# A change to a kernel

A Trainium2 kernel in raw Bass. Each change is traced through the code before it is run; then its result is given, and at the end why.

## The inputs

From the reference program:

~~~python
kernel_name = 'mk_gnn_preln_d1_gnn_r8_5a9f36'
_drawn_inputs = setup_inputs
def setup_inputs(seed: int=0):
    np.random.seed(seed)
    _w = jnp.asarray
    def _rec_inputs():
        import jax
        import jax.numpy as jnp
        _gk = jax.random.key(seed)
        x = -0.000202 + 1 * jax.random.normal(jax.random.fold_in(_gk, 1), (6250, 64), jnp.float32)
        src = jax.random.randint(jax.random.fold_in(_gk, 2), (200000,), 0, 6250, jnp.int32)
        dst = jax.random.randint(jax.random.fold_in(_gk, 3), (200000,), 0, 6250, jnp.int32)
        _o = jnp.argsort(dst, stable=True)
        src = src[_o]
        dst = dst[_o]
        return (x, src, dst)
    x, src, dst = _rec_inputs()
    def _L0_gnn_setup():
        import jax, jax.numpy as jnp
        import numpy as np
        N_NODES = 12500
        N_EDGES = 200000
        D = 64
        def _ngcf_conv(x, W1, W2, src, dst, n_nodes):
            ones = jnp.ones(src.shape[0], dtype=x.dtype)
            deg_out = jnp.clip(jax.ops.segment_sum(ones, src, num_segments=n_nodes), 1.0)
            deg_in = jnp.clip(jax.ops.segment_sum(ones, dst, num_segments=n_nodes), 1.0)
            norm = jax.lax.rsqrt(deg_out[src] * deg_in[dst])
            h_src = x[src]
            h_dst = x[dst]
            msg = (h_src @ W1 + h_src * h_dst @ W2) * norm[:, None]
            agg = jax.ops.segment_sum(msg, dst, num_segments=n_nodes)
            return x @ W1 + agg
        key = jax.random.key(seed)
        ks = jax.random.split(key, 8)
        s = 1.0 / np.sqrt(D)
        return {'x': jax.random.normal(ks[0], (N_NODES, D), dtype=jnp.float32), 'edge_src': jax.random.randint(ks[1], (N_EDGES,), 0, N_NODES, dtype=jnp.int32), 'edge_dst': jax.random.randint(ks[2], (N_EDGES,), 0, N_NODES, dtype=jnp.int32), 'W1_1': jax.random.normal(ks[3], (D, D), dtype=jnp.float32) * s, 'W2_1': jax.random.normal(ks[4], (D, D), dtype=jnp.float32) * s, 'W1_2': jax.random.normal(ks[5], (D, D), dtype=jnp.float32) * s, 'W2_2': jax.random.normal(ks[6], (D, D), dtype=jnp.float32) * s}
    _L0_gnn_all = _L0_gnn_setup()
    _L0_gnn_in = {k: v for k, v in _L0_gnn_all.items() if k in ('W1_1', 'W2_1', 'W1_2', 'W2_2')}
    del _L0_gnn_all
    return {'x': x, 'src': src, 'dst': dst, 'L0_gnn_W1_1': _L0_gnn_in['W1_1'], 'L0_gnn_W2_1': _L0_gnn_in['W2_1'], 'L0_gnn_W1_2': _L0_gnn_in['W1_2'], 'L0_gnn_W2_2': _L0_gnn_in['W2_2']}
def setup_inputs(seed=0):
    import zlib
    import numpy as np
    out = dict(_drawn_inputs(seed))
    spreads = {}
    factors = {}
    for name, (base, spread) in spreads.items():
        noise = np.random.default_rng([zlib.crc32(name.encode()), seed]).standard_normal(out[name].shape)
        drawn = base * np.exp(spread * noise) if base else spread * noise
        out[name] = jnp.asarray(drawn.astype(out[name].dtype))
    for name, factor in factors.items():
        out[name] = (out[name] * factor).astype(out[name].dtype)
    return out
~~~

## The kernel

This version passes the check below. Parts that the changes do not touch are left out, as marked.

~~~python
from contextlib import ExitStack
import concourse.bass as bass
from concourse import mybir
from concourse.alu_op_type import AluOpType as ALU
FP32 = mybir.dt.float32
BF16 = mybir.dt.bfloat16
FP16 = mybir.dt.float16
FP8 = mybir.dt.float8e4
FP8E5 = mybir.dt.float8e5
I32 = mybir.dt.int32
U32 = mybir.dt.uint32
I16 = mybir.dt.int16
U16 = mybir.dt.uint16
ACT = mybir.ActivationFunctionType
AX = mybir.AxisListType
NODES, D, EDGES = 6250, 64, 200000
P, Q = 125, 50
BLOCKS = 49
WORDS = 16
PERWORD = 8
GROUPS = BLOCKS * WORDS
TILES, ROWS = 7, 112
PER_TILE = BLOCKS // TILES
SPAN = 384
STEPS = SPAN // 128
# ... lines 26 to 28 left out
SROWS = EDGES // ROWLEN
SAMPLES = ROWLEN // GRAIN
LASTBEGIN = (EDGES - SPAN) // GRAIN
LOS_RING = 3
HOT_RING = 4
SAVED_RING = 2
EARLY_TILES = 4
EPS = 1e-5
UNIT = 2.0 ** -9
# ... lines 38 to 40 left out
SC0 = 2.0 ** 12
PITCH = 130
PIECE = 7
HALF = 8 * (Q - 1)
COLS = HALF + Q - 1
UNITS = 2 * BLOCKS
USTEPS = BSTEPS // 2
# ... lines 48 to 52 left out
EARLY = 26
LATE = 40
class Kit:
    pass
class Chain:
    def __init__(self, eng, sem):
        self.eng, self.sem, self.n = eng, sem, 0
    def __call__(self, ins):
        self.n += 1
        ins.then_inc(self.sem, 1)
# ... lines 63 to 66 left out
def node_rows(dram, s, b0, b1):
    rows = 32
    if b1 == BLOCKS and b0 == BLOCKS - 1:
        rows = len(range(128 * b0 + s, NODES, 4))
    return bass.AP(dram.tensor, dram.offset + (128 * b0 + s) * D, [[4 * D, rows], [128 * D, b1 - b0], [1, D]]), rows
def gnn(nc, x, src, dst, w1_1, w2_1, w1_2, w2_2, out):
    weights = (w1_1, w2_1, w1_2, w2_2)
    with ExitStack() as ctx:
        flag = ctx.enter_context(nc.sbuf_tensor("flag", [1, 1], I32))
# ... lines 76 to 81 left out
def fast_path(nc, c, x, src, dst, weights, out, flag):
    def sb(name, shape, dt):
        return c.enter_context(nc.sbuf_tensor(name, shape, dt))
    def ps(name, shape, dt=FP32):
        return c.enter_context(nc.psum_tensor(name, shape, dt))
    def sem(name):
        return c.enter_context(nc.semaphore(name))
    stab = nc.dram_tensor("samples", [SROWS, SAMPLES], I32, kind="Internal").ap()
    rtab = nc.dram_tensor("rows_table", [ROWS, 3, SPAN], FP16, kind="Internal").ap()
# ... lines 91 to 93 left out
    words = sb("words", [128, BLOCKS, Q, WORDS], U16)
    x_sb = sb("x_sb", [128, BLOCKS, D], FP32)
    h = sb("h", [128, BLOCKS, D], FP32)
    late = sb("late", [128, BLOCKS * PITCH], FP16)
    los = sb("los", [128, LOS_RING, BSTEPS, 128], BF16)
    hots = sb("hots", [128, HOT_RING, USTEPS, Q - 1], FP16)
# ... lines 100 to 115 stand in the diff
    group0 = sb("group0", [ROWS, TILES], FP32)
    offset = sb("offset", [ROWS, TILES], FP32)
    before = sb("before", [ROWS, TILES], FP32)
    begin = sb("begin", [ROWS, TILES], FP32)
    begin_i = sb("begin_i", [ROWS, TILES], U32)
# ... lines 121 to 127 left out
    stats = sb("stats", [128, BLOCKS, 6], FP32)
# ... lines 129 to 134 left out
    power = sb("power", [128, 1], FP32)
    scale1 = sb("scale1", [128, 1], FP32)
    unscale1 = sb("unscale1", [128, 1], FP32)
# ... lines 138 to 150 stand in the diff
        at = t * 4 * SPAN if t < EARLY_TILES else (BLOCKS - 9 + 2 * (t - EARLY_TILES)) * Q * WORDS
        home = late if t < EARLY_TILES else flat_words
        fine.append(home[0:ROWS, at:at + 4 * SPAN].bitcast(I32).rearrange("p (k e) -> p k e", k=2))
    parts1 = late[:].rearrange("p (q c) -> p q c", c=PITCH)
    los_flat = los[:].rearrange("p a s c -> p (a s c)")
    los_1, los_2 = los_flat[:, BSTEPS * 128:2 * BSTEPS * 128], los_flat[:, 2 * BSTEPS * 128:]
    dst_i = los_2[0:SROWS, 0:2 * ROWLEN].bitcast(I32)
    later = los_2[0:SROWS, 2 * ROWLEN:2 * ROWLEN + GROUPS]
    first = los_2[0:SROWS, 2 * ROWLEN + GROUPS:2 * ROWLEN + 3 * GROUPS].bitcast(FP32)
    window = los_1[0:ROWS, 0:2 * TILES * SAMPLES].bitcast(I32).rearrange("p (t e) -> p t e", t=TILES)
    samples = los_1[0:SROWS, 2 * TILES * SAMPLES:2 * (TILES + 1) * SAMPLES].bitcast(I32)
    junk = los_1[0:ROWS, 2 * (TILES + 1) * SAMPLES:(3 * TILES + 2) * SAMPLES].rearrange("p (t e) -> p t e", t=TILES)
    words_late = flat_words[:, (BLOCKS - 3) * Q * WORDS:].bitcast(FP32)
    wabs = words_late[:, 448:512]
    norms = words_late[:, 512:640]
    of_v = words_late[0:96, 640:640 + 3 * (Q - 1)].rearrange("p (k v) -> p k v", k=3)
    parts0 = los_flat[:, 0:BLOCKS * PITCH].bitcast(FP16).rearrange("p (q c) -> p q c", c=PITCH)
# ... lines 168 to 175 stand in the diff
    work_f = work[:].bitcast(FP32)
    s_hi = [work_f[:, i * D:(i + 1) * D] for i in range(2)]
    s_sum = [work_f[:, (2 + i) * D:(3 + i) * D] for i in range(2)]
    g1 = [work_f[:, (4 + i) * D:(5 + i) * D] for i in range(2)]
    pair = [work_f[:, (6 + 2 * i) * D:(8 + 2 * i) * D].rearrange("p (k f) -> p k f", k=2) for i in range(2)]
    pair_t = [work_f[:, (10 + 2 * i) * D:(12 + 2 * i) * D] for i in range(2)]
    slab = [ps(f"slab{i}", [128, 512]) for i in range(2)]
    diff = [ps(f"diff{i}", [128, 2, 512]) for i in range(2)]
    turn_t = ps("turn_t", [128, 512])
    iota_bank = ps("iota_bank", [128, 512])
    bound_ps = turn_t[:, 3 * 128:3 * 128 + D]
# ... lines 187 to 193 stand in the diff
    dst_in = sem("dst_in")
    consts = sem("consts")
    samples_ready = sem("samples_ready")
# ... lines 197 to 217 left out
    words_copied = sem("words_copied")
    hist_added = sem("hist_added")
    turned = sem("turned")
    keys_ready = sem("keys_ready")
    los_ready = sem("los_ready")
    slab_ready = sem("slab_ready")
    slab_saved = sem("slab_saved")
# ... lines 225 to 232 left out
    pool_steps = sem("pool_steps")
    stats_ready = sem("stats_ready")
    normed = sem("normed")
# ... lines 236 to 241 stand in the diff
    tile_ready = sem("tile_ready")
    acc_ready = sem("acc_ready")
    hi_saved = sem("hi_saved")
    s_ready = sem("s_ready")
    clip_ready = sem("clip_ready")
    root_ready = sem("root_ready")
# ... lines 248 to 251 left out
    z_used = sem("z_used")
    g1_ready = sem("g1_ready")
    hi1_ready = sem("hi1_ready")
# ... lines 255 to 259 left out
    POSITIONS = 2 * BLOCKS
    BEGIN = {t: UPT * (t - 1) - 8 for t in range(2, TILES)}
    DECODE = {u0 + after: (t, step) for t, u0 in BEGIN.items() for step, after in enumerate((0, 1, 2, 8, 9))}
# ... lines 263 to 267 left out
    STATS, PER_BLOCK = 11, 5
    MOMENTS = {38: 0, 39: 1, 40: 2}
# ... lines 270 to 275 stand in the diff
    def pairs_of(u):
        return (STEPS * (u + 1) + 1) // 2
    def pairs_beside(u):
        first = 3 * (u // 2) + 4
        return [m for m in ((first, first + 1) if u % 2 == 0 else (first + 2,)) if m < UNITS * STEPS // 2]
    with nc.Block() as block:
        @block.sync
        def _(sp):
# ... lines 284 to 294 left out
            for layer in range(2):
                for k in range(2):
                    sp.dma_start(wt[k * D:(k + 1) * D, layer], weights[2 * layer + k]).then_inc(w_in, 16)
            sp.wait_ge(stack_zeroed, 1)
            sp.wait_ge(rows_ready, 1)
            for j in range(PER_TILE):
                for k in range(3):
                    sp.dma_start(stack[32 * k:32 * k + 16, 0, j], rows[16 * j:16 * j + 16, k]).then_inc(first_in[j], 16)
            for t in range(1, TILES):
                sp.wait_ge(rows_ready, t + 1)
                sp.dma_start(rtab, rows[:]).then_inc(rows_out, 16)
# ... lines 306 to 321 left out
        def _(pool):
            nc.gpsimd.iota(first, [[PERWORD, GROUPS]], base=0, channel_multiplier=0,
                           allow_small_or_imprecise_dtypes=True).then_inc(consts, 1)
            nc.gpsimd.iota(group0[:], [[PERWORD * ROWS, TILES]], base=0, channel_multiplier=PERWORD,
# ... lines 326 to 331 left out
            nc.gpsimd.iota(word_no[:], [[1, WORDS]], base=0, channel_multiplier=0,
                           allow_small_or_imprecise_dtypes=True).then_inc(consts, 1)
            nc.gpsimd.memset(identb[:], 0.0).then_inc(consts, 1)
            nc.gpsimd.memset(ident[:], 0.0).then_inc(consts, 1)
# ... lines 336 to 342 stand in the diff
            def find_window(t):
                nc.gpsimd.indirect_dma_start(
                    out=window[:, t, :], out_offset=None, in_=stab,
                    in_offset=bass.IndirectOffsetOnAxis(ap=row_i[:, t:t + 1], axis=0)).then_inc(
                        window_in[min(t, 1)], 16)
            def fetch(t, k):
                nc.gpsimd.indirect_dma_start(
                    out=fine[t][:, k], out_offset=None, in_=(src_rows, dst_rows)[k],
# ... lines 351 to 360 stand in the diff
            p = Chain(pool, pool_steps)
            def decode(t, step):
                sources, targets = fine[t][:, 0], fine[t][:, 1]
                if step == 0:
                    pool.wait_ge(fine_in[t], 32)
                    pool.wait_ge(rows_ready, t)
                    p(nc.gpsimd.tensor_scalar(q_i, sources, -63.5, 1.0 / 128, ALU.add, ALU.mult))
                elif step == 1:
                    p(nc.gpsimd.tensor_scalar(q_rows[:], q_i, -float(MID), 1.0, ALU.add, ALU.mult))
                elif step == 2:
                    nc.gpsimd.tensor_scalar(place, targets, offset[:, t:t + 1], 2048.0, ALU.add,
                                            ALU.mult).then_inc(place_ready, 1)
                elif step == 3:
                    pool.wait_ge(exact_ready, t - 1)
                    p(nc.gpsimd.tensor_tensor(out=rows[:, 1], in0=q_rows[:], in1=rows[:, 0], op=ALU.mult))
                else:
                    nc.gpsimd.tensor_tensor(out=rows[:, 2], in0=q_rows[:], in1=rows[:, 1],
                                            op=ALU.mult).then_inc(rows_ready, 1)
            def moments(n):
                mean_e, mean_o = stats[:, :, 1], stats[:, :, 4]
                if n == 0:
                    pool.wait_ge(stats_ready, BLOCKS)
                    p(nc.gpsimd.tensor_tensor(out=neg_mean[:], in0=mean_e, in1=mean_o, op=ALU.add))
                    p(nc.gpsimd.tensor_tensor(out=spread[:, 0], in0=mean_e, in1=mean_o, op=ALU.subtract))
# ... lines 385 to 387 left out
                else:
                    p(nc.gpsimd.tensor_tensor(out=spread[:, 1], in0=stats[:, :, 2], in1=stats[:, :, 5], op=ALU.add))
                    p(nc.gpsimd.tensor_scalar(spread[:, 0], spread[:, 0], D / 4.0, 0.0, ALU.mult, ALU.add))
                    nc.gpsimd.tensor_tensor(out=var[:], in0=spread[:, 0], in1=spread[:, 1],
                                            op=ALU.add).then_inc(var_ready, 1)
            def apply_norm(step, i):
                qs = slice(i * PIECE, (i + 1) * PIECE)
# ... lines 395 to 433 left out
        def _(dve):
# ... lines 435 to 468 left out
            def decode_early(t):
# ... lines 470 to 476 left out
                nc.vector.scalar_tensor_tensor(p_rows[:], q_i, -128.0, sources, ALU.mult, ALU.add).then_inc(p_saved, 1)
# ... lines 478 to 482 left out
            def weigh(t):
                dve.wait_ge(place_ready, t - 1)
                dve.wait_ge(turned, t)
                nc.vector.scalar_tensor_tensor(p_rows[:], q_i, -128.0, fine[t][:, 0], ALU.mult, ALU.add).then_inc(p_saved, 1)
                dve.wait_ge(rows_out, 16 * (t - 1))
                nc.vector.scalar_tensor_tensor(rows[:, 0].bitcast(U16), place, 8 * 2048.0, place, ALU.is_le,
                                               ALU.mult).then_inc(exact_ready, 1)
            def low_hots(b):
                steps = slice(b * BSTEPS, (b + 1) * BSTEPS)
                dve.wait_ge(keys_ready, b // PER_TILE + 1)
                if b >= LOS_RING:
                    dve.wait_ge(slab_ready, 2 * (b - LOS_RING + 1))
                key = keys[:, steps, :].unsqueeze(2).to_broadcast([128, BSTEPS, 64, 2])
                val = (iota_ps.rearrange("e (v t) -> e v t", t=2).unsqueeze(1)
                       .to_broadcast([128, BSTEPS, 64, 2]))
                nc.vector.tensor_tensor(out=los[:, b % LOS_RING].rearrange("e s (v t) -> e s v t", t=2),
                                        in0=key, in1=val, op=ALU.is_equal).then_inc(los_ready, 1)
            def norm_stats(b):
                if b == STATS:
                    dve.wait_ge(x_in, 16 * 8)
                for q in range(PER_BLOCK * (b - STATS), min(PER_BLOCK * (b - STATS + 1), BLOCKS)):
                    if q >= 0:
                        nc.vector.bn_stats(stats[:, q], x_sb[:, q]).then_inc(stats_ready, 1)
# ... lines 506 to 508 left out
            def second_scale():
                dve.wait_ge(bound_ready, 1)
                nc.vector.tensor_reduce(out=bound[:], in_=bound_ps, axis=AX.X, op=ALU.max).then_inc(bound_read, 1)
                dve.wait_ge(bound_read, 1)
                v(nc.vector.tensor_scalar(bound[:], bound[:], 2.0 ** -60, None, ALU.max))
                v(nc.vector.tensor_scalar(power[:].bitcast(I32), bound[:].bitcast(I32), 0x7F800000, None,
                                          ALU.bitwise_and))
                v(nc.vector.tensor_scalar(scale1[:].bitcast(I32), power[:].bitcast(I32), -1.0, float(254 << 23),
                                          ALU.mult, ALU.add))
# ... lines 518 to 529 stand in the diff
                        ins = nc.vector.tensor_scalar(to, packed, 2 * s, 0x03030303, ALU.logical_shift_right,
                                                      ALU.bitwise_and)
                ins.then_inc(tile_ready, 1)
            find_begin(0, 1)
            decode_early(0)
            for b in range(BLOCKS):
# ... lines 536 to 540 left out
                if b in WEIGH_BESIDE:
                    weigh(WEIGH_BESIDE[b])
                if b == FIRST_SCALE:
                    first_scale()
                if b == SECOND_SCALE:
                    second_scale()
                norm_stats(b)
# ... lines 548 to 585 stand in the diff
                dve.wait_ge(hi_saved, n + 1)
                if n < BLOCKS:
                    dve.wait_ge(root_ready, n + 1)
# ... lines 589 to 595 stand in the diff
                                            ALU.max).then_inc(clip_ready, 1)
                dve.wait_ge(s_ready, n + 1)
                nc.vector.tensor_tensor(out=pair[a][:, 1], in0=s_sum[a], in1=h[:, b], op=ALU.mult)
                if n < BLOCKS:
                    dve.wait_ge(clip_ready, n + 1)
                nc.vector.scalar_tensor_tensor(pair[a][:, 0], h[:, b], root[:, b:b + 1], s_sum[a],
                                               ALU.mult, ALU.add).then_inc(pair_ready, 1)
                if n < BLOCKS:
                    v(nc.vector.reciprocal(rdi[:, b:b + 1], root[:, b:b + 1]))
                    v(nc.vector.tensor_tensor(out=rdi_sc1[:, b:b + 1], in0=rdi[:, b:b + 1], in1=rdo_sc1[:, b:b + 1],
                                              op=ALU.mult))
            def finish(n):
                b, a = n % BLOCKS, n % 2
                dve.wait_ge(z_ready, n + 1)
                if n < BLOCKS:
                    if n >= 2:
                        dve.wait_ge(hi1_ready, n - 1)
                    nc.vector.tensor_scalar(g1[a], turn_z[a][:, 0:D], rdi_sc1[:, b:b + 1], 0.0,
                                            ALU.mult, ALU.max).then_inc(g1_ready, 1)
                    dve.wait_ge(hi1_ready, n + 1)
                    nc.vector.tensor_tensor(out=parts1[:, b, D:2 * D], in0=g1[a], in1=parts1[:, b, 0:D],
                                            op=ALU.subtract).then_inc(parts1_ready, 1)
# ... lines 618 to 626 stand in the diff
                                            op=ALU.add).then_inc(totals_ready, 1)
                if n == BLOCKS + 4:
                    dve.wait_ge(totals_summed, 1)
                    v(nc.vector.tensor_scalar(checks[:], sum_ps[0:1, 0:2], float(EDGES), None, ALU.is_equal))
                    v(nc.vector.tensor_tensor(out=flag[:], in0=checks[:, 0:1], in1=checks[:, 1:2], op=ALU.mult))
                if n < POSITIONS:
# ... lines 633 to 640 stand in the diff
            for t in range(TILES):
                ins = nc.tensor.matmul(row_ps[0:ROWS, t:t + 1], later[:, t * ROWS:(t + 1) * ROWS], onesb[0:SROWS],
                                       start=True, stop=True)
            ins.then_inc(rows_counted, 1)
            def turn(t):
# ... lines 646 to 650 left out
                for j in range(STEPS):
                    ins = nc.tensor.matmul(turn_t[:, j * ROWS:(j + 1) * ROWS], p_rows[:, j * 128:(j + 1) * 128],
                                           identb[0:ROWS, 0:ROWS], start=True, stop=True)
                ins.then_inc(turned, 1)
            def weigh_hots(m):
                if m >= 2:
                    pe.wait_ge(weights_ready, m - 1)
                for bank, (u, k) in enumerate(slots(m)):
# ... lines 659 to 664 left out
                    ins = nc.tensor.matmul(diff[m % 2][:, bank, 0:HALF],
                                           stack[0:80, t % 2, j, k * 128:(k + 1) * 128],
                                           select[0:80, i * HALF:(i + 1) * HALF], start=True, stop=True)
                ins.then_inc(diff_ready, 1)
            def products(u):
                if u >= 2:
                    pe.wait_ge(slab_saved, u - 1)
                pe.wait_ge(weights_ready, pairs_of(u))
                pe.wait_ge(los_ready, u // 2 + 1)
                mine = slab[u % 2][:]
                for step in range(USTEPS):
                    group = step // STEPS
                    to = bass.AP(mine.tensor, mine.offset, [mine.ap[0], [(group + 1) * BLOCKS, 2], [1, BLOCKS]])
                    pairs = hots[:, u % HOT_RING, step].bitcast(FP8E5).rearrange("e (v k) -> e k v", k=2)
                    ins = nc.tensor.matmul(to, los[:, u // 2 % LOS_RING, u % 2 * USTEPS + step], pairs,
                                           start=(step == 0), stop=(step == USTEPS - 1), skip_group_check=True)
                ins.then_inc(slab_ready, 1)
# ... lines 682 to 686 left out
            for u in range(UNITS):
# ... lines 688 to 694 left out
                if u == BOUND:
                    pe.wait_ge(wabs_ready, 1)
                    pe.wait_ge(consts, 14)
# ... lines 698 to 704 stand in the diff
                if n >= 2:
                    pe.wait_ge(t_saved, n - 1)
                nc.tensor.transpose(t_ps[a][:, 0:128], pair[a].rearrange("p k f -> p (k f)"),
                                    ident[:]).then_inc(t_ready, 1)
            def weigh(n):
                a = n % 2
                pe.wait_ge(t_saved, n + 1)
                if n >= 2:
                    if n - 2 < BLOCKS:
                        pe.wait_ge(z_used, n - 1)
                    else:
                        pe.wait_ge(y_ready, n - 1 - BLOCKS)
# ... lines 717 to 741 stand in the diff
                                         stop=True).then_inc(totals_summed, 1)
                ins.then_inc(acc_ready, 1)
            turn_pair(POSITIONS - 1)
            weigh(POSITIONS - 1)
        @block.scalar
        def _(act):
            def save_keys(t):
                act.wait_ge(turned, t + 1)
                to = keys[:, t * ROWS * STEPS:(t + 1) * ROWS * STEPS, :].rearrange("e (i j) d -> e j i d", j=STEPS)
                nc.scalar.activation(to, turn_t[:, 0:STEPS * ROWS].rearrange("e (j i) -> e j i", j=STEPS)
                                     .unsqueeze(3).to_broadcast([128, STEPS, ROWS, 2]), ACT.Copy).then_inc(keys_ready, 1)
            def save_weights(m):
                act.wait_ge(diff_ready, m + 1)
                (u, k), (u1, k1) = slots(m)
                if u1 >= HOT_RING:
                    act.wait_ge(slab_ready, u1 - HOT_RING + 1)
                to = hots[:, u % HOT_RING, k]
                step = ((u1 - u) * USTEPS + k1 - k) * BLOCKS
                nc.scalar.activation(bass.AP(to.tensor, to.offset, [to.ap[0], [step, 2], [STEPS * BLOCKS, 8], [1, BLOCKS]]),
                                     diff[m % 2][:, :, 0:HALF].rearrange("p i (g v) -> p i g v", v=BLOCKS),
                                     ACT.Relu, scale=BOTH / EDGE_UNIT).then_inc(weights_ready, 1)
            def save_words(u):
                act.wait_ge(slab_ready, u + 1)
                if u // 2 >= SAVED_RING:
                    act.wait_ge(words_copied, u // 2 - SAVED_RING + 1)
                    act.wait_ge(hist_added, u // 2 - SAVED_RING + 2)
                nc.scalar.activation(saved[:, u // 2 % SAVED_RING, u % 2], slab[u % 2][:, 0:COLS], ACT.Copy,
                                     bias=MAGIC).then_inc(slab_saved, 1)
# ... lines 770 to 772 left out
            for u in range(UNITS):
# ... lines 774 to 776 left out
                    save_keys(KEYS_AFTER[u])
                if u == STD_AFTER:
                    act.wait_ge(var_ready, 1)
# ... lines 780 to 792 stand in the diff
            def save_t(n):
                act.wait_ge(t_ready, n + 1)
# ... lines 795 to 824 stand in the diff
        return c.enter_context(nc.sbuf_tensor(name, shape, dt))
    def ps(name, shape, c=c, dt=FP32):
        return c.enter_context(nc.psum_tensor(name, shape, dt))
    def sem(name, c=c):
        return c.enter_context(nc.semaphore(name))
    kit.sb, kit.ps, kit.sem = sb, ps, sem
# ... lines 831 to 838 left out
    kit.rdo = sb("e_rdo", [128, Q], FP32)
    kit.rdi = sb("e_rdi", [128, Q], FP32)
    h, wt, ident = kit.h, kit.wt, kit.ident
    with ExitStack() as c1:
# ... lines 843 to 852 left out
        with nc.Block() as block:
# ... lines 854 to 866 left out
            def _(dve):
# ... lines 868 to 872 left out
                nc.vector.tensor_tensor(out=h[0:P], in0=h[0:P], in1=mean[:].unsqueeze(2).to_broadcast([P, Q, D]),
                                        op=ALU.add).then_inc(centred, 1)
                dve.wait_ge(squared, 1)
                v(nc.vector.tensor_reduce(out=var[:], in_=sq[:], axis=AX.X, op=ALU.add))
                nc.vector.tensor_scalar(var[:], var[:], 1.0 / D, EPS, ALU.mult, ALU.add).then_inc(var_ready, 1)
# ... lines 878 to 885 left out
            def _(act):
# ... lines 887 to 889 left out
                nc.scalar.activation(var[:], var[:], ACT.Sqrt).then_inc(std_ready, 1)
    return kit
def general_path(nc, kit):
    x_v, out_v, src, dst = kit.x_v, kit.out_v, kit.src, kit.dst
    sb, ps, sem, tally = kit.sb, kit.ps, kit.sem, kit.tally
    ident, ones, wt, h, rdo, rdi = kit.ident, kit.ones, kit.wt, kit.h, kit.rdo, kit.rdi
    TILES = EDGES // P
    gtab = nc.dram_tensor("g_table", [NODES, D], FP32, kind="Internal").ap()
    stab = nc.dram_tensor("s_table", [NODES + P, D], FP32, kind="Internal").ap()
    with ExitStack() as c:
# ... lines 900 to 914 left out
        rows = sb("e_rows", [P, D], FP32, c)
        sums = sb("e_sums", [P, D], FP32, c)
# ... lines 917 to 936 left out
        def scatter(name, to, gather):
            with ExitStack() as c1:
# ... lines 939 to 950 left out
                with nc.Block() as block:
                    @block.sync
                    def _(sp):
# ... lines 954 to 958 left out
                        with sp.Fori(0, TILES) as t:
# ... lines 960 to 962 left out
                            sp.dma_start(to_row[:], to.rearrange("(t p) -> t p", p=P)[bass.ds(t, 1), :]
                                         .to_broadcast([P, P])).then_inc(indices, 16)
# ... lines 965 to 972 left out
                    def _(pool):
                        pool.wait_ge(tables, 32 if gather else 16)
                        pool.sem_inc(tile_free, 1)
                        with pool.Fori(0, TILES) as t:
                            if gather:
                                wait_alone(pool, indices, t * PER_TILE + PER_TILE, tally)
                                nc.gpsimd.indirect_dma_start(
                                    out=rows[:], out_offset=None, in_=gtab,
                                    in_offset=bass.IndirectOffsetOnAxis(ap=from_i[:], axis=0)).then_inc(gathered, 16)
                            wait_alone(pool, put_ready, t + 1, tally)
                            wait_alone(pool, sums_ready, t + 1, tally)
                            nc.gpsimd.indirect_dma_start(
                                out=stab, out_offset=bass.IndirectOffsetOnAxis(ap=put[:], axis=0), in_=sums[:],
                                in_offset=None, compute_op=ALU.add).then_inc(scattered, 16)
# ... lines 987 to 989 left out
                    def _(dve):
                        with dve.Fori(0, TILES) as t:
# ... lines 992 to 1002 left out
                            nc.vector.tensor_tensor(out=gap[:], in0=spare[:], in1=to_f[:],
                                                    op=ALU.subtract).then_inc(index_steps, 1)
                            wait_alone(dve, index_steps, t * 4 + 4, tally)
                            nc.vector.scalar_tensor_tensor(put[:], gap[:], repeats[:], to_f[:], ALU.mult,
                                                           ALU.add).then_inc(put_ready, 1)
                            wait_alone(dve, added, t + 1, tally)
                            nc.vector.tensor_copy(sums[:], sums_ps[:, 0:D]).then_inc(sums_ready, 1)
# ... lines 1010 to 1029 left out
        for n, (to, r) in enumerate(((src, rdo), (dst, rdi))):
            scatter(f"e_deg{n}", to, False)
            with nc.Block() as block:
                @block.vector
                def _(dve):
                    nc.vector.tensor_scalar(r[0:P], s[:, :, 0], 1.0, None, ALU.max).then_inc(clipped, 1)
                    dve.wait_ge(rooted, n + 1)
                    nc.vector.reciprocal(r[0:P], r[0:P]).then_inc(inverted, 1)
                    dve.wait_ge(inverted, n + 1)
                @block.scalar
                def _(act):
                    act.wait_ge(clipped, n + 1)
                    nc.scalar.activation(r[0:P], r[0:P], ACT.Sqrt).then_inc(rooted, 1)
        for layer in range(2):
            with nc.Block() as block:
                @block.vector
                def _(dve):
                    nc.vector.tensor_tensor(out=g[:], in0=h[0:P], in1=rdo[0:P].unsqueeze(2).to_broadcast([P, Q, D]),
                                            op=ALU.mult).then_inc(made, 1)
                    dve.wait_ge(made, layer + 1)
            scatter(f"e_s{layer}", dst, True)
            with ExitStack() as c1:
                x_in = sem(f"e_x_in{layer}", c1) if layer == 1 else None
                y_ready = sem(f"e_y_ready{layer}", c1) if layer == 1 else None
                y_out = sem(f"e_y_out{layer}", c1) if layer == 1 else None
                with nc.Block() as block:
                    @block.vector
                    def _(dve):
                        with dve.Fori(0, Q) as q:
# ... lines 1059 to 1063 left out
                            wait_alone(dve, z_ready, q + layer * Q + 1, tally)
# ... lines 1065 to 1067 left out
                            wait_alone(dve, zt_ready, q + layer * Q + 1, tally)
                            nc.vector.tensor_tensor(out=zo[:], in0=z_ps[:, 0:D], in1=zt[:],
                                                    op=ALU.add).then_inc(zo_ready, 1)
                            wait_alone(dve, zo_ready, q + layer * Q + 1, tally)
                            nc.vector.tensor_scalar(h[0:P, col], zo[:].unsqueeze(1), 0.0 if layer == 0 else -3.4e38,
                                                    None, ALU.max).then_inc(h_ready, 1)
                            wait_alone(dve, h_ready, q + layer * Q + 1, tally)
                        if layer == 1:
                            dve.wait_ge(x_in, 16)
                            nc.vector.tensor_tensor(out=h[0:P], in0=h[0:P], in1=g[:], op=ALU.add).then_inc(y_ready, 1)
                    @block.tensor
                    def _(pe):
                        with pe.Fori(0, Q) as q:
                            wait_alone(pe, tri_ready, q + layer * Q + 1, tally)
# ... lines 1082 to 1084 left out
                            wait_alone(pe, tri_t_ready, q + layer * Q + 1, tally)
# ... lines 1086 to 1091 left out
                    def _(act):
                        with act.Fori(0, Q) as q:
                            wait_alone(act, turned, q + layer * Q + 1, tally)
                            nc.scalar.activation(tri_t[:], tri_ps[:, 0:3 * P].rearrange("f (k p) -> f k p", k=3),
                                                 ACT.Copy).then_inc(tri_t_ready, 1)
# ... lines 1097 to 1122 left out
~~~

## The check

Each version is built for the chip and then run in the instruction-level simulator with its race detector on. The run must end, and the outputs must be finite and agree with the reference within bounds. A version can fail by a data race, a semaphore race, a deadlock, NaN or inf, wrong values, a read of memory that it has not written, or a refusal by the build. The simulator fills memory that was never written with NaN and refuses most reads of bytes that still belong to an earlier tile. The race detector takes semaphore waits and drains, with what follows from them, as order. Queue order serves between TensorE's matmuls and transposes, except in the row-tile case below; on another engine it does not order a compute instruction's write after an earlier compute instruction's read, whatever the distance. It also counts as data races, when nothing orders them, two engines on one PSUM bank and 32-partition quadrant, reads included; two matmuls from different row tiles of one tiling mode into one bank and quadrant; and two Pool instructions in which different Q7 cores both read or both write the same 16 partitions, the cores being counted from each operand's start partition. A wait on an engine's compute instruction covers its earlier compute instructions. Most reads of SBUF or PSUM bytes last written under another tensor's name are refused, padding included.

## Change 1, to the kernel above

~~~diff
--- before.py
+++ after.py
@@ -100,16 +100,12 @@
     saved = sb("saved", [128, SAVED_RING, 2, COLS], FP32)
     mixed = sb("mixed", [128, KEYLEN + STACKLEN], BF16)
     work = sb("work", [128, 4 * SPAN], I32)
-    p_rows = sb("p_rows_sb", [ROWS, SPAN], BF16)
-    q_rows = sb("q_rows", [ROWS, SPAN], FP16)
-    rows = sb("rows", [ROWS, 3, SPAN], FP16)
-    select = sb("select", [96, WORDS * (Q - 1)], FP16)
+    early = sb("early", [128, 2 * Q * 32], FP16)
     part_i = sb("part_i", [96, 1], I32)
     part_f = sb("part_f", [96, 1], FP32)
     word_no = sb("word_no", [96, WORDS], FP32)
     mask = sb("mask", [96, WORDS], FP32)
     hist = sb("hist", [128, 2, Q - 1], I32)
-    degrees = sb("degrees", [128, Q - 1], I32)
     last = sb("last", [SROWS, 1], FP32)
     row_f = sb("row_f", [ROWS, TILES], FP32)
     row_i = sb("row_i", [ROWS, TILES], U32)
@@ -138,13 +134,14 @@
     rdo = sb("rdo", [128, BLOCKS], FP32)
     rdo_sc0 = sb("rdo_sc0", [128, BLOCKS], FP32)
     rdo_sc1 = sb("rdo_sc1", [128, BLOCKS], FP32)
-    deg_in = sb("deg_in", [128, BLOCKS], FP32)
-    root_in = sb("root_in", [128, BLOCKS], FP32)
-    root = sb("root", [128, BLOCKS], FP32)
-    rdi = sb("rdi", [128, BLOCKS], FP32)
-    rdi_sc1 = sb("rdi_sc1", [128, BLOCKS], FP32)
     totals = sb("totals", [128, 2], FP32)
     checks = sb("checks", [1, 2], FP32)
+    rows = early[0:ROWS, 0:3 * SPAN].rearrange("p (k e) -> p k e", k=3)
+    p_rows = early[0:ROWS, 3 * SPAN:4 * SPAN].bitcast(BF16)
+    q_rows = early[0:ROWS, 4 * SPAN:5 * SPAN]
+    select = early[0:96, 5 * SPAN:5 * SPAN + WORDS * (Q - 1)]
+    of_stats = stats[:].rearrange("p b s -> p (b s)")
+    deg_in, root_in, root, rdi, rdi_sc1, degrees = [of_stats[:, i * BLOCKS:(i + 1) * BLOCKS] for i in range(6)]
     flat_words = words[:].rearrange("p b q w -> p (b q w)")
     fine = []
     for t in range(TILES):
@@ -168,8 +165,9 @@
     scaled = los_flat[:, 128 * 64:128 * 64 + 2 * BLOCKS * D].bitcast(FP32).rearrange("p (q f) -> p q f", f=D)
     keys = mixed[:, 0:KEYLEN].rearrange("p (s t) -> p s t", t=2)
     stack = mixed[:, KEYLEN:KEYLEN + STACKLEN].bitcast(FP16).rearrange("p (a j e) -> p a j e", a=2, j=PER_TILE)
-    tiles = mixed[:, 0:Q * 128].bitcast(FP8).rearrange("p (a q c) -> p a q c", a=2, c=128)
-    tile_words = mixed[:, 0:Q * 128].bitcast(I32).rearrange("p (a q c) -> p a q c", a=2, c=32)
+    tile_homes = [mixed[:, i * Q * 64:(i + 1) * Q * 64] for i in range(2)] + [early[:]]
+    tiles = [home.bitcast(FP8).rearrange("p (q c) -> p q c", c=128) for home in tile_homes]
+    tile_words = [home.bitcast(I32).rearrange("p (q c) -> p q c", c=32) for home in tile_homes]
     q_i = work[0:ROWS, 0:SPAN]
     p_i = work[0:ROWS, SPAN:2 * SPAN]
     place = work[0:ROWS, 2 * SPAN:3 * SPAN].bitcast(FP32)
@@ -187,7 +185,7 @@
     row_ps = diff[1][:, 1, 0:TILES]
     iota_pairs = iota_bank[:, 0:64]
     iota_ps = iota_pairs.bitcast(BF16)
-    acc = [diff[0][:, i] for i in range(2)]
+    acc = [diff[0][:, 0], diff[0][:, 1], iota_bank]
     turn_z = [diff[1][:, i] for i in range(2)]
     t_ps = [turn_t, slab[0]]
     sum_ps = slab[1]
@@ -236,6 +234,8 @@
     h_ready = sem("h_ready")
     deg_ready = sem("deg_ready")
     deg_rooted = sem("deg_rooted")
+    deg_summed = sem("deg_summed")
+    rdo_ready = sem("rdo_ready")
     scaled_ready = sem("scaled_ready")
     hi0_ready = sem("hi0_ready")
     parts0_ready = sem("parts0_ready")
@@ -270,6 +270,10 @@
     STD_AFTER, STD_BESIDE = 42, 25
     APPLY = 51
     NORM = {APPLY + 3 * i: (i % 2, i // 2) for i in range(2 * (BLOCKS // PIECE))}
+    PIECES = ((0, 3), (3, 7), (7, 14), (14, 21), (21, 28), (28, 35), (35, 42), (42, 49))
+    TOGETHER = 3
+    TURNS = {3: {20: 0}, 4: {9: 1, 26: 2}, 5: {9: 3, 26: 4}}
+    WEIGHS = {3: {40: 0}, 4: {18: 1, 40: 2}, 5: {18: 3, 40: 4}}
     STORES = ((0, 16), (16, 32), (32, 42), (42, 48), (48, 49))
     def slots(m):
         return [((2 * m + i) // STEPS, (2 * m + i) % STEPS) for i in range(2)]
@@ -336,7 +340,7 @@
             pool.wait_ge(consts, 8)
             nc.gpsimd.affine_select(out=identb[:], in_=identb[:], compare_op=ALU.not_equal, fill=1.0,
                                     base=0, pattern=[[-1, 128]], channel_multiplier=1).then_inc(consts, 1)
-            nc.gpsimd.memset(hist[:].bitcast(FP32), -(2.0 ** -53)).then_inc(hist_added, 1)
+            nc.gpsimd.memset(hist[:].bitcast(FP32), -(2.0 ** 97)).then_inc(hist_added, 1)
             nc.gpsimd.memset(words[:, :, Q - 1:Q, :], 0).then_inc(consts, 1)
             pool.wait_ge(row_ready, 1)
             pool.wait_ge(samples_out, 32)
@@ -351,10 +355,11 @@
                     in_offset=bass.IndirectOffsetOnAxis(ap=begin_i[:, t:t + 1], axis=0)).then_inc(fine_in[t], 16)
             def keep_words(b):
                 pool.wait_ge(slab_saved, 2 * b + 2)
-                pool.wait_ge(hist_added, b + 1)
                 both = saved[:, b % SAVED_RING]
-                nc.gpsimd.tensor_tensor(out=hist[:], in0=hist[:], in1=both[:, :, 0:Q - 1].bitcast(I32),
-                                        op=ALU.add).then_inc(hist_added, 1)
+                if b < BLOCKS - 1:
+                    pool.wait_ge(hist_added, b + 1)
+                    nc.gpsimd.tensor_tensor(out=hist[:], in0=hist[:], in1=both[:, :, 0:Q - 1].bitcast(I32),
+                                            op=ALU.add).then_inc(hist_added, 1)
                 low = both[:, :, Q - 1:COLS].bitcast(U16).rearrange("p i (w q k) -> p q i w k", w=8, k=2)
                 nc.gpsimd.tensor_scalar(words[:, b, 0:Q - 1, :].rearrange("p q (i w) -> p q i w", i=2), low[:, :, :, :, 0],
                                         1.0, 0.0, ALU.mult, ALU.add).then_inc(words_copied, 1)
@@ -518,12 +523,14 @@
                 v(nc.vector.tensor_scalar(scale1[:], scale1[:], 2.0 ** 14, None, ALU.mult))
                 v(nc.vector.tensor_scalar(unscale1[:], power[:], 2.0 ** -14 / UNIT, None, ALU.mult))
             def unpack(n):
-                if n >= 2:
-                    dve.wait_ge(acc_ready, n - 1)
+                if n >= 3:
+                    dve.wait_ge(acc_ready, n - 2)
+                if n == BLOCKS - 1:
+                    dve.wait_ge(words_copied, BLOCKS)
                 packed = words[:, n % BLOCKS].rearrange("p q w -> p (q w)").bitcast(I32).rearrange(
                     "p (q w) -> p q w", w=WORDS // 2)
                 for s in range(4):
-                    to = tile_words[:, n % 2, :, 8 * s:8 * s + 8]
+                    to = tile_words[n % 3][:, :, 8 * s:8 * s + 8]
                     if s == 0:
                         ins = nc.vector.tensor_scalar(to, packed, 0x03030303, None, ALU.bitwise_and)
                     else:
@@ -548,38 +555,41 @@
                 if b == STD_BESIDE:
                     dve.wait_ge(std_ready, 1)
                     nc.vector.reciprocal(rstd[:], std[:]).then_inc(rstd_ready, 1)
-            dve.wait_ge(words_copied, 2)
+            dve.wait_ge(words_copied, 3)
             dve.wait_ge(los_ready, BLOCKS)
             dve.wait_ge(diff_ready, UNITS * STEPS // 2)
-            unpack(0)
-            unpack(1)
-            dve.wait_ge(hist_added, BLOCKS + 1)
-            v(nc.vector.tensor_tensor(out=degrees[:], in0=hist[:, 0], in1=hist[:, 1], op=ALU.add))
-            nc.vector.tensor_scalar(rdo[:], degrees[:], 1.0, None, ALU.max).then_inc(deg_ready, 1)
+            for n in range(TOGETHER):
+                unpack(n)
+            dve.wait_ge(hist_added, BLOCKS)
+            nc.vector.tensor_tensor(out=rdo[:], in0=hist[:, 0], in1=hist[:, 1], op=ALU.add).then_inc(deg_summed, 1)
+            dve.wait_ge(deg_summed, 1)
+            dve.wait_ge(slab_ready, UNITS - 1)
+            nc.vector.tensor_tensor(out=degrees, in0=rdo[:], in1=slab[0][:, 0:Q - 1], op=ALU.add).then_inc(deg_summed, 1)
+            dve.wait_ge(deg_summed, 2)
+            dve.wait_ge(slab_ready, UNITS)
+            nc.vector.tensor_tensor(out=degrees, in0=degrees, in1=slab[1][:, 0:Q - 1], op=ALU.add).then_inc(deg_summed, 1)
+            dve.wait_ge(deg_summed, 3)
+            nc.vector.tensor_scalar(rdo[:], degrees, 1.0, None, ALU.max).then_inc(deg_ready, 1)
             nc.vector.memset(parts0[:, :, 128:129], 1.0 / UNIT)
-            nc.vector.tensor_reduce(out=totals[:, 0:1], in_=degrees[:], axis=AX.X, op=ALU.add)
             dve.wait_ge(deg_rooted, 1)
-            v(nc.vector.reciprocal(rdo[:], rdo[:]))
-            v(nc.vector.tensor_scalar(rdo_sc0[:], rdo[:], SC0, None, ALU.mult))
+            nc.vector.reciprocal(rdo_sc0[:], rdo[:]).then_inc(rdo_ready, 1)
+            dve.wait_ge(rdo_ready, 1)
             dve.wait_ge(normed, BLOCKS // PIECE)
             def scaled_piece(i):
-                qs = slice(i * PIECE, (i + 1) * PIECE)
-                nc.vector.scalar_tensor_tensor(scaled[:, qs], h[:, qs], 0.0,
-                                               rdo_sc0[:, qs].unsqueeze(2).to_broadcast([128, PIECE, D]),
-                                               ALU.max, ALU.mult).then_inc(scaled_ready, 1)
+                qs = slice(*PIECES[i])
+                nc.vector.tensor_tensor(out=scaled[:, qs], in0=h[:, qs],
+                                        in1=rdo_sc0[:, qs].unsqueeze(2).to_broadcast([128, qs.stop - qs.start, D]),
+                                        op=ALU.mult).then_inc(scaled_ready, 1)
             def low_piece(i):
-                qs = slice(i * PIECE, (i + 1) * PIECE)
+                qs = slice(*PIECES[i])
                 dve.wait_ge(hi0_ready, i + 1)
-                nc.vector.tensor_tensor(out=parts0[:, qs, D:2 * D], in0=scaled[:, qs], in1=parts0[:, qs, 0:D],
-                                        op=ALU.subtract).then_inc(parts0_ready, 1)
-            PIECES = BLOCKS // PIECE
+                nc.vector.scalar_tensor_tensor(parts0[:, qs, D:2 * D], scaled[:, qs], 0.0, parts0[:, qs, 0:D],
+                                               ALU.max, ALU.subtract).then_inc(parts0_ready, 1)
             scaled_piece(0)
-            for i in range(1, PIECES):
+            for i in range(1, len(PIECES)):
                 scaled_piece(i)
                 low_piece(i - 1)
-            low_piece(PIECES - 1)
-            dve.wait_ge(words_copied, BLOCKS)
-            nc.vector.tensor_scalar(rdo_sc1[:], rdo[:], scale1[:, 0:1], None, ALU.mult)
+            low_piece(len(PIECES) - 1)
             def sums(n):
                 b, a = n % BLOCKS, n % 2
                 unscale = 1.0 / (SC0 * UNIT) if n < BLOCKS else unscale1[:, 0:1]
@@ -589,7 +599,7 @@
                     dve.wait_ge(h_ready, n + 1)
                 if n >= 2:
                     dve.wait_ge(t_ready, n - 1)
-                nc.vector.scalar_tensor_tensor(s_sum[a], acc[a][:, D:2 * D], unscale, s_hi[a],
+                nc.vector.scalar_tensor_tensor(s_sum[a], acc[n % 3][:, D:2 * D], unscale, s_hi[a],
                                                ALU.mult, ALU.add).then_inc(s_ready, 1)
                 if n < BLOCKS:
                     nc.vector.tensor_scalar(root[:, b:b + 1], root_in[:, b:b + 1], 1.0, None,
@@ -618,9 +628,22 @@
                 else:
                     nc.vector.scalar_tensor_tensor(x_sb[:, b], turn_z[a][:, 0:D], rdi[:, b:b + 1], x_sb[:, b],
                                                    ALU.mult, ALU.add).then_inc(y_ready, 1)
-            for n in range(POSITIONS + 1):
-                if n > 0:
-                    finish(n - 1)
+            unpack(3)
+            sums(0)
+            nc.vector.tensor_reduce(out=totals[:, 0:1], in_=degrees, axis=AX.X, op=ALU.add)
+            unpack(4)
+            v(nc.vector.tensor_scalar(rdo[:], rdo_sc0[:], 1.0 / SC0, None, ALU.mult))
+            v(nc.vector.tensor_scalar(rdo_sc1[:], rdo[:], scale1[:, 0:1], None, ALU.mult))
+            sums(1)
+            finish(0)
+            sums(2)
+            unpack(5)
+            finish(1)
+            sums(3)
+            finish(2)
+            unpack(6)
+            for n in range(TOGETHER + 1, POSITIONS + 1):
+                finish(n - 1)
                 if n == BLOCKS:
                     dve.wait_ge(root_ready, BLOCKS)
                     nc.vector.tensor_reduce(out=totals[:, 1:2], in_=deg_in[:], axis=AX.X,
@@ -633,8 +656,8 @@
                     if n >= BLOCKS:
                         dve.wait_ge(z_used, min(n - BLOCKS + 1, BLOCKS))
                     sums(n)
-                    if n + 2 < POSITIONS:
-                        unpack(n + 2)
+                    if n + 3 < POSITIONS:
+                        unpack(n + 3)
         @block.tensor
         def _(pe):
             pe.wait_ge(later_ready, 1)
@@ -698,7 +721,7 @@
                     nc.tensor.matmul(bound_ps, norms, wabs, start=True, stop=True).then_inc(bound_ready, 1)
                 if u in TURN_AFTER:
                     turn(TURN_AFTER[u])
-            pe.wait_ge(slab_saved, UNITS)
+            pe.wait_ge(los_ready, BLOCKS)
             def turn_pair(n):
                 a = n % 2
                 pe.wait_ge(pair_ready, n + 1)
@@ -717,25 +740,33 @@
                         pe.wait_ge(z_used, BLOCKS)
                 nc.tensor.matmul(turn_z[a][:, 0:D], pair_t[a], wt[:, n // BLOCKS], start=True,
                                  stop=True).then_inc(z_ready, 1)
-            for n in range(POSITIONS):
-                a, layer = n % 2, n // BLOCKS
+            pe.wait_ge(tile_ready, TOGETHER)
+            for i in range(len(PIECES) + 1):
+                pe.wait_ge(parts0_ready, min(i + 1, len(PIECES)))
+                for n, (q0, q1) in ((n, PIECES[i - (n == 2)]) for n in range(TOGETHER) if 0 <= i - (n == 2) < len(PIECES)):
+                    for q in range(q0, q1):
+                        ins = nc.tensor.matmul(acc[n][:, 0:2 * D + 1], tiles[n][:, q], parts0[:, q, 0:2 * D + 1],
+                                               start=(q == 0), stop=(q == BLOCKS - 1))
+                    if q1 == BLOCKS:
+                        ins.then_inc(acc_ready, 1)
+            pe.wait_ge(slab_saved, UNITS)
+            for n in range(TOGETHER, POSITIONS):
+                layer = n // BLOCKS
+                turns, weighs = TURNS.get(n, {EARLY: n - 1}), WEIGHS.get(n, {LATE: n - 1})
                 parts, width = (parts0, 2 * D + 1) if layer == 0 else (parts1, 2 * D)
                 pe.wait_ge(tile_ready, n + 1)
-                if n >= 2:
-                    pe.wait_ge(s_ready, n - 1)
+                pe.wait_ge(s_ready, n - 2)
                 if n == BLOCKS:
                     pe.wait_ge(parts1_ready, BLOCKS - 1)
                 for q in range(BLOCKS):
-                    if n == 0 and q % PIECE == 0:
-                        pe.wait_ge(parts0_ready, q // PIECE + 1)
                     if n == BLOCKS and q == BLOCKS - 1:
                         pe.wait_ge(parts1_ready, BLOCKS)
-                    ins = nc.tensor.matmul(acc[a][:, 0:width], tiles[:, a, q], parts[:, q, 0:width],
+                    ins = nc.tensor.matmul(acc[n % 3][:, 0:width], tiles[n % 3][:, q], parts[:, q, 0:width],
                                            start=(q == 0), stop=(q == BLOCKS - 1))
-                    if n and q == EARLY:
-                        turn_pair(n - 1)
-                    if n and q == LATE:
-                        weigh(n - 1)
+                    if q in turns:
+                        turn_pair(turns[q])
+                    if q in weighs:
+                        weigh(weighs[q])
                     if n == BLOCKS + 2 and q == LATE:
                         pe.wait_ge(totals_ready, 1)
                         nc.tensor.matmul(sum_ps[0:1, 0:2], ones[:], totals[:], start=True,
@@ -780,13 +811,16 @@
                     act.wait_ge(consts, 14)
                     nc.scalar.activation(std[:], var[:], ACT.Sqrt, scale=1.0 / D,
                                          bias=eps[:, 0:1]).then_inc(std_ready, 1)
+                if u < UNITS - 2:
+                    save_words(u)
+            act.wait_ge(deg_ready, 1)
+            nc.scalar.activation(rdo[:], rdo[:], ACT.Sqrt, scale=SC0 ** -2).then_inc(deg_rooted, 1)
+            for i, (q0, q1) in enumerate(PIECES):
+                act.wait_ge(scaled_ready, i + 1)
+                nc.scalar.activation(parts0[:, q0:q1, 0:D], scaled[:, q0:q1], ACT.Relu).then_inc(hi0_ready, 1)
+            act.wait_ge(deg_summed, 3)
+            for u in range(UNITS - 2, UNITS):
                 save_words(u)
-            act.wait_ge(deg_ready, 1)
-            nc.scalar.activation(rdo[:], rdo[:], ACT.Sqrt).then_inc(deg_rooted, 1)
-            for i in range(BLOCKS // PIECE):
-                qs = slice(i * PIECE, (i + 1) * PIECE)
-                act.wait_ge(scaled_ready, i + 1)
-                nc.scalar.activation(parts0[:, qs, 0:D], scaled[:, qs], ACT.Copy).then_inc(hi0_ready, 1)
             def keep_positive(n):
                 act.wait_ge(normed, BLOCKS // PIECE)
                 nc.scalar.activation(h[:, n], h[:, n], ACT.Relu).then_inc(h_ready, 1)
@@ -795,30 +829,43 @@
                 if n >= 2:
                     act.wait_ge(z_ready, n - 1)
                 nc.scalar.activation(pair_t[n % 2], t_ps[n % 2][:, 0:128], ACT.Copy).then_inc(t_saved, 1)
-            for n in range(POSITIONS + 1):
-                if n:
-                    save_t(n - 1)
-                    if n - 1 < BLOCKS:
-                        act.wait_ge(g1_ready, n)
-                        nc.scalar.activation(parts1[:, n - 1, 0:D], g1[(n - 1) % 2], ACT.Copy).then_inc(hi1_ready, 1)
-                        nc.scalar.activation(h[:, n - 1], turn_z[(n - 1) % 2][:, 0:D], ACT.Relu,
-                                             scale=rdi[:, n - 1:n]).then_inc(z_used, 1)
-                if n < POSITIONS:
-                    b, a = n % BLOCKS, n % 2
-                    unscale = 1.0 / (SC0 * UNIT) if n < BLOCKS else unscale1[:, 0:1]
-                    if n == 0:
-                        act.wait_ge(scaled_ready, BLOCKS // PIECE)
-                        keep_positive(0)
-                    act.wait_ge(acc_ready, n + 1)
-                    if n >= 2:
-                        act.wait_ge(s_ready, n - 1)
-                    nc.scalar.activation(s_hi[a], acc[a][:, 0:D], ACT.Copy, scale=unscale).then_inc(hi_saved, 1)
-                    if n < BLOCKS:
-                        nc.scalar.activation(deg_in[:, b:b + 1], acc[a][:, 2 * D:2 * D + 1], ACT.Copy)
-                        nc.scalar.activation(root_in[:, b:b + 1], acc[a][:, 2 * D:2 * D + 1],
-                                             ACT.Sqrt).then_inc(root_ready, 1)
-                    if n + 1 < BLOCKS:
-                        keep_positive(n + 1)
+            def save_layer(n):
+                act.wait_ge(g1_ready, n + 1)
+                nc.scalar.activation(parts1[:, n, 0:D], g1[n % 2], ACT.Copy).then_inc(hi1_ready, 1)
+                nc.scalar.activation(h[:, n], turn_z[n % 2][:, 0:D], ACT.Relu, scale=rdi[:, n:n + 1]).then_inc(z_used, 1)
+            def save_sums(n):
+                b, a = n % BLOCKS, n % 2
+                unscale = 1.0 / (SC0 * UNIT) if n < BLOCKS else unscale1[:, 0:1]
+                if n == 0:
+                    keep_positive(0)
+                act.wait_ge(acc_ready, n + 1)
+                if n >= 2:
+                    act.wait_ge(s_ready, n - 1)
+                nc.scalar.activation(s_hi[a], acc[n % 3][:, 0:D], ACT.Copy, scale=unscale).then_inc(hi_saved, 1)
+                if n < BLOCKS:
+                    nc.scalar.activation(deg_in[:, b:b + 1], acc[n % 3][:, 2 * D:2 * D + 1], ACT.Copy)
+                    nc.scalar.activation(root_in[:, b:b + 1], acc[n % 3][:, 2 * D:2 * D + 1],
+                                         ACT.Sqrt).then_inc(root_ready, 1)
+                if n + 1 < BLOCKS:
+                    keep_positive(n + 1)
+            save_sums(0)
+            save_sums(1)
+            save_t(0)
+            save_sums(2)
+            save_layer(0)
+            save_sums(3)
+            save_t(1)
+            save_layer(1)
+            save_t(2)
+            save_layer(2)
+            for n in range(TOGETHER + 1, POSITIONS + 1):
+                if n < POSITIONS and n == TOGETHER + 1:
+                    save_sums(n)
+                save_t(n - 1)
+                if n - 1 < BLOCKS:
+                    save_layer(n - 1)
+                if n < POSITIONS and n > TOGETHER + 1:
+                    save_sums(n)
 def general_start(nc, c, x, src, dst, weights, out):
     kit = Kit()
     def sb(name, shape, dt, c=c):
~~~

### Trace

1. Inventory of the diff, in order.
 - `p_rows`, `q_rows`, `rows` and `select` become slices of one tensor `early`. `degrees`, `deg_in`, `root_in`, `root`, `rdi` and `rdi_sc1` become slices of `stats`.
 - A third tile home is `early`, and a third accumulator is `iota_bank`.
 - Semaphores `deg_summed` and `rdo_ready` are added, with tables `PIECES`, `TURNS` and `WEIGHS`.
 - The `hist` seed goes from -(2^-53) to -(2^97), and `keep_words` skips the histogram for block 48.
 - `unpack` uses ring 3, with a `words_copied` wait only at n = 48.
 - DVE takes the last block's degrees from `slab`. Scaling moves the relu and SC0.
 - The DVE, PE and ACT schedules for the first positions are written out by hand.
 - ACT saves slabs 96 and 97 after the parts pieces.

2. Sizes. `early` has 2*50*32 = 3200 fp16 elements, 6400 bytes. `select` ends at 1920 + 784 = 2704. As FP8 it is 50*128 = 6400, as I32 50*32 = 1600. Six slices of 49 fill 294 = 49*6 elements of `stats`. All fit, and the names stay single.

3. Is `early` still in use when `unpack(2)` writes it? `select` and `stack` feed the diff matmuls, and DVE waits `diff_ready` 147 = 98*3/2. `p_rows` is read by PE turns issued before the last of those matmuls. The rtab stores read `rows`; the stack load that waits on `rows_out` is in left-out lines.

4. Is `stats` free? Pool's `moments` reads all end at `var_ready`. ACT waits for it before `std_ready`, and DVE waits `std_ready` at `STD_BESIDE`. `deg_in` and `root_in` are written by ACT after its own `var_ready` wait. No conflict.

5. Histogram seed. -(2^-53) has bits 0xA5000000, so 49*M is 0x5B000000 modulo 2^32. -(2^97) is 0xF0000000, so 48*M must be 0x10000000. M = 0x4B000000 satisfies both: 49*0x4B = 0xE5B and 48*0x4B = 0xE10. The new seed matches 48 additions, and the raw slab columns add the last block without the magic bias.

6. Slab reads by DVE. `slab_ready` 97 means unit 96 is in slab[0]; 98 means unit 97 is in slab[1]. ACT touches them only after `deg_summed` 3. PE's `products(96)` waited `slab_saved` 95, so ACT's read of unit 94 is past. PE uses slab[0] for transposes only after `slab_saved` 98. Ordered. The steps through `rdo` and `degrees` wait `deg_summed` 1, 2, 3, then `deg_rooted` and `rdo_ready`.

7. Arithmetic. sqrt(deg/SC0^2) inverted is SC0/sqrt(deg). The high part is relu(scaled), and the low part is max(scaled, 0) minus the high part. Values hold.

8. Banks. `acc[2]` = `iota_bank` was read by `low_hots`; PE waits `los_ready` 49. diff[0] was drained: `products(97)` waits `weights_ready` 147. Position n reuses bank n%3 after `s_ready` n-2, which covers position n-3. DVE's `sums` waits `hi_saved` and `root_ready`, so it does not meet ACT in the bank.

9. Could the hand schedule hang?
 - PE n=3 needs tile 4 and `s_ready` 1. `unpack(3)` needs `acc_ready` 1, then `sums(0)` follows. Turn 0 at q=20 needs `pair_ready` 1. Weigh 0 at q=40 needs `t_saved` 1, after ACT's `save_sums(1)`, which needs only `acc_ready` 2.
 - PE n=4: turn 1 needs `pair_ready` 2. Weigh 1 needs `save_t(1)`, after `save_sums(3)`, with `acc_ready` 4 and `s_ready` 2 both reached. Turn 2 needs `sums(2)`. Weigh 2 needs `save_t(2)`, after `save_layer(1)`, which needs `finish(1)` and `z_ready` 2.
 - PE n=5: turn 3 needs `sums(3)`. Weigh 3 needs `save_t(3)`, after `save_sums(4)` with `acc_ready` 5. Turn 4 needs `finish(3)` and `sums(4)`. Weigh 4 needs `save_t(4)`, the first item of ACT's n=5.
 - From n=6 the regular pattern resumes. No cycle.

10. Removed waits. The old DVE code had `dve.wait_ge(hist_added, BLOCKS + 1)` and, before the main loop, `dve.wait_ge(words_copied, BLOCKS)`. Both are gone from those places. What now orders Pool's writes of `words` before `unpack(n)` reads `words[:, n % BLOCKS]`?
 - n = 0..2: `dve.wait_ge(words_copied, 3)`. Covered.
 - n = 3 onward: the next Pool wait on DVE is `dve.wait_ge(hist_added, BLOCKS)`, value 49.
 - `hist_added` is 1 after the memset and b+2 after block b, so 49 is block 47's histogram add.
 - In `keep_words(b)` the add comes first and the copy into `words[:, b, ...]` with `words_copied` second. A wait on block 47's add covers copies for blocks 0..46, not the copy for block 47.
 - n = 48: `if n == BLOCKS - 1: dve.wait_ge(words_copied, BLOCKS)`. Covers everything, but only from there.
 So block 47 is the remaining case.

11. When is block 47 read? `unpack(n + 3)` at n = 44 gives `unpack(47)`; `unpack(48)` with its wait comes at n = 45. Before `unpack(47)` DVE waits `acc_ready` 45, which is PE's.

12. Does an indirect path carry Pool's copy of block 47 (`words_copied` 48) to DVE?
 - ACT `save_words(96)` and `(97)`: `words_copied` 48-2+1 = 47, `hist_added` 48. Block 46 only.
 - PE: `slab_saved` 98 comes from ACT, carrying the same 47. `tile_ready` is DVE's own.
 - `normed` 7: Pool norm steps sit at positions up to 51 + 3*13 = 90, while `keep_words(47)` needs `slab_saved` 96. The Pool loop is left out; by those positions `normed` precedes that copy.
 - `h_ready`, `hi_saved`, `root_ready`, `z_ready` and `hi1_ready` come from ACT or PE, whose printed Pool waits stop at the values above.
 No printed edge orders it. `keep_words(48)` follows on Pool, but DVE learns of it only at `unpack(48)`.

13. Are these the same bytes? Pool writes `words[:, 47, 0:49, :]`, and DVE reads all of `words[:, 47]` as I32. They overlap, on different engines. The Trainium skill's architecture overview says that engines run in parallel and are ordered only through semaphores. The distance in time is large, so values would come out right, but the race detector counts waits and not elapsed time.

14. Other touched accesses. `keep_positive(0)` lost its scaled wait, but ACT already waited `scaled_ready` 8 in the piece loop. `parts0` and `scaled` overwrite `los` only after `slab_ready` 98. Both close.

15. Weighing. Values, space and schedule hold. The one open access is `unpack(47)` reading block 47 of `words`, with Pool's copy ordered only by a wait that comes one unpack later. It is unordered on every schedule unless a left-out line adds an edge. The forecast is a data race between Pool's write and DVE's read.

Verdict before the run: it fails with a data race (chance of passing: 20 in 100).

### Result

The version read memory that it had not written, or went out of bounds.

~~~text
RuntimeError: Attempt to read data for sbuf tensor rdo_sc1 (id: 49) accessed memory that's uninitialized
~~~

## Trying a fix

The message names `rdo_sc1`, a DVE operand no instruction had yet written. Change 1 removed the early `rdo_sc1` scaling and put its replacement after `unpack(4)`. But `sums(0)` stands above it, and for n < `BLOCKS` every `sums` ends with `rdi_sc1[:, b:b + 1]` taking `rdo_sc1[:, b:b + 1]` as `in1`. Column 0 is therefore read before its writer is issued on the same engine. Both `rdo` and `rdo_sc1` scalings must precede `sums(0)`; the slot after `unpack(3)` keeps the hand schedule. A second reader lacks its producer's order, as steps 10 to 13 found: `unpack(47)` is covered only to `words_copied` 47 and needs 48. Its wait moves from n = 48 to n = 47.

~~~diff
--- before.py
+++ after.py
@@ -526,5 +526,5 @@
                 if n >= 3:
                     dve.wait_ge(acc_ready, n - 2)
-                if n == BLOCKS - 1:
+                if n == BLOCKS - 2:
                     dve.wait_ge(words_copied, BLOCKS)
                 packed = words[:, n % BLOCKS].rearrange("p q w -> p (q w)").bitcast(I32).rearrange(
@@ -630,9 +630,9 @@
                                                    ALU.mult, ALU.add).then_inc(y_ready, 1)
             unpack(3)
+            v(nc.vector.tensor_scalar(rdo[:], rdo_sc0[:], 1.0 / SC0, None, ALU.mult))
+            v(nc.vector.tensor_scalar(rdo_sc1[:], rdo[:], scale1[:, 0:1], None, ALU.mult))
             sums(0)
             nc.vector.tensor_reduce(out=totals[:, 0:1], in_=degrees, axis=AX.X, op=ALU.add)
             unpack(4)
-            v(nc.vector.tensor_scalar(rdo[:], rdo_sc0[:], 1.0 / SC0, None, ALU.mult))
-            v(nc.vector.tensor_scalar(rdo_sc1[:], rdo[:], scale1[:, 0:1], None, ALU.mult))
             sums(1)
             finish(0)
~~~

All 49 columns of `rdo_sc1` are written before the first `sums`, from `rdo_sc0` and `scale1`, which DVE has already produced. The moved lines wait for no other engine. The earlier wait for `words_copied` 49 cannot close a cycle: Pool's last copy needs `slab_saved` 98, which ACT reaches before `save_sums(0)`. The main risk is a further race that the early stop hid, most likely around `early` and the left-out store waits. Chance of passing: 77 in 100.

The patched version passed the check.

The pass confirms that no read of unwritten `rdo_sc1` is left; the patched version was not run on a chip. The move cures the fault and keeps the hand schedule. It puts two DVE instructions ahead of `sums(0)`. The hunk in `unpack` asks for more than block 47 needs: 48 copies would do, and it waits for 49, giving up `unpack(47)` beside block 48's copy. No run tested that hunk alone.

## Why change 1 failed

The check's rule decides: a DVE operand's read of memory that the version has not written is refused. Before the change, the scaling stood ahead of `def sums(n)`, so every call found it done.

A chip would be harmed too, by the code's data flow (not run). `finish(0)` scales by `rdi_sc1[:, 0:1]` to make `g1[0]`, which becomes block 0 of `parts1`; that factor would rest on leftover bytes, and nothing printed recomputes it.

The trace in hindsight. No step visited `rdo_sc1`. Step 7 checked the SC0 arithmetic but not the two lines that make `rdo_sc1`, so its "Values hold" does not reach them. Step 9 traced `sums(0)` only for semaphores, taking its operands as ready. Writing out the DVE order beside the unchanged tail of `sums` shows the read first. Step 15's "Values, space and schedule hold" is therefore false, and so is its "one open access".

The race of steps 10 to 13 stands on the printed lines: the wait for `hist_added` 49 ends at block 47's add, and its copy comes after that. Pool's loop is left out, so an order made there cannot be ruled out. The run stopped on the other fault, so no run shows the race. The patched version does not have it, because DVE waits for `words_copied` 49 before `unpack(47)`.

To carry over. When a change moves a computation later, list every operand that the helper calls placed ahead of it read, including lines of the helper that the diff does not show, and find each operand's first write, either earlier in that engine's order with a wait or an explicit drain between, or on another engine behind a wait that the call has passed.
